# Two-layer image block: channel attention, gated depthwise FFN, axial linear attention

A Trainium2 kernel in Tile, and a series of changes to it. Each change is traced through the code, then its result is given.

The kernel runs in stages that hand data on through the DRAM tiles `projd`, `td`, `yd`, `xmd` and `hd`. In `stage_c2` a loop over 64 channel pairs and pairs of images loads `gate` and `val` windows of 32 rows, with even and odd pixels in separate 64-partition halves, and TensorE applies the depthwise kernels as banded matmuls. Each sum lives in one `mm` tile of 2 KiB, one PSUM bank out of six under that tag. One 128-row matmul, `full`, opens a bank, and 64-row matmuls from `parts` add the remaining taps. ScalarE then takes Gelu of the gate, VectorE multiplies it by the value into `ys`, and DMAs store it in `yd`; the scheduler places semaphores from the dependences between accesses to tiles, and `tick` is a VectorE read that stands between two groups of matmuls on a value bank.

## The inputs

The reference program's inputs, by name, type and shape:

~~~text
x: float32 [4, 64, 256, 256]
L0_conv_ln1_w: float32 [64]
L0_conv_ln1_b: float32 [64]
L0_conv_in_proj_w: float32 [64, 64]
L0_conv_qkv_w: float32 [96, 32]
L0_conv_qkv_dw: float32 [96, 1, 3, 3]
L0_conv_out_proj_w: float32 [64, 64]
L0_conv_temperature: float32 [4, 1, 1]
L0_conv_attn_scales: float32 [4]
L0_conv_gate_w1: float32 [16, 32]
L0_conv_gate_b1: float32 [16]
L0_conv_gate_w2: float32 [1, 16]
L0_conv_gate_b2: float32 [1]
L0_conv_lgce_pre_w: float32 [32, 32]
L0_conv_lgce_pre_b: float32 [32]
L0_conv_lgce_post_w: float32 [32, 32]
L0_conv_lgce_post_b: float32 [32]
L0_conv_cbam_m1w: float32 [8, 1, 4]
L0_conv_cbam_m1b: float32 [8, 1]
L0_conv_cbam_m2w: float32 [8, 4, 1]
L0_conv_cbam_m2b: float32 [8, 4]
L0_conv_cbam_spw: float32 [8, 1, 4]
L0_conv_cbam_spb: float32 [8, 1]
L0_conv_ln2_w: float32 [64]
L0_conv_ln2_b: float32 [64]
L0_conv_ffn_in_w: float32 [256, 64]
L0_conv_dw3_w: float32 [192, 1, 3, 3]
L0_conv_dw5_w: float32 [64, 1, 5, 5]
L0_conv_ffn_out_w: float32 [64, 128]
L0_conv_fft_W: float32 [64, 1, 1, 8, 5]
L1_conv_row_wq: float32 [4, 64]
L1_conv_row_bq: float32 [4]
L1_conv_row_wk: float32 [4, 64]
L1_conv_row_bk: float32 [4]
L1_conv_row_wv: float32 [64, 64]
L1_conv_row_bv: float32 [64]
L1_conv_row_wo: float32 [64, 64]
L1_conv_row_bo: float32 [64]
L1_conv_col_wq: float32 [4, 64]
L1_conv_col_bq: float32 [4]
L1_conv_col_wk: float32 [4, 64]
L1_conv_col_bk: float32 [4]
L1_conv_col_wv: float32 [64, 64]
L1_conv_col_bv: float32 [64]
L1_conv_col_wo: float32 [64, 64]
L1_conv_col_bo: float32 [64]
L1_conv_rn_g: float32 [64]
L1_conv_rn_b: float32 [64]
L1_conv_cn_g: float32 [64]
L1_conv_cn_b: float32 [64]
L1_conv_fn_g: float32 [64]
L1_conv_fn_b: float32 [64]
L1_conv_w1: float32 [256, 64]
L1_conv_b1: float32 [256]
L1_conv_w2: float32 [64, 256]
L1_conv_b2: float32 [64]
~~~

## The kernel

This version passes the check below. Parts that the changes do not touch are left out, as marked.

~~~python
from contextlib import ExitStack
import numpy as np
import concourse.bass as bass
import concourse.tile as tile
from concourse import mybir
from concourse._compat import with_exitstack
F32 = mybir.dt.float32
AF = mybir.ActivationFunctionType
ALU = mybir.AluOpType
AX = mybir.AxisListType
C, H, W = 64, 256, 256
HW = H * W
NPAIR = H // 2
EPS = 1e-5
LN_S = 1.0 / C
STEP3 = (((1, 1),), ((-1, 0),))
STEP5 = (((-1, 0), (1, 0), (1, 1)), ((-1, 1), (1, 1), (-1, 0)))
def _prep(a):
    f = np.float32
    P = {}
    grp = "k"
    def put(name, v, rows=None):
        v = np.asarray(v, f)
        P[name] = grp, v.reshape(v.shape[0] if rows is None else rows, -1)
    def bd(m, n):
        m = np.asarray(m)
        out = np.zeros((n, m.shape[0], n, m.shape[1]), f)
        for i in range(n):
            out[i, :, i, :] = m
        return out.reshape(n * m.shape[0], n * m.shape[1])
    def col(v, n):
        return np.tile(np.asarray(v).reshape(-1), n)[:, None]
# ... lines 33 to 51 left out
    for j in range(4):
        for po in (0, 1):
            dy = j - po
            if 0 <= dy <= 2:
                for dx in range(3):
                    qa[j, :, dx, po, :] = qkv[:64].T
                    qd[j, :, dx, po, :] = dwq[:64, dy, dx][None, :]
                    vd[:, dx, (0, 1, 3)[dy]] = dwq[64:, dy, dx]
    put("qkA", qa, 128)
    put("qkD", qd, 128)
    g1 = np.zeros((128, 2, 16), f)
    for par in (0, 1):
        g1[64 + par * 32:96 + par * 32, par, :] = L0["gate_w1"].T
    put("g1T", g1)
    put("g1b", col(L0["gate_b1"], 8))
    g2 = np.zeros((8, 16, 8), f)
    for i in range(8):
        g2[i, :, i] = L0["gate_w2"][0]
# ... lines 70 to 83 left out
    put("presum", np.tile(pre.T, (2, 4)))
    m1 = np.zeros((8, 4, 4, 8, 4), f)
    sp = np.zeros((4, 8, 4, 4, 8, 4), f)
    for g in range(8):
        for c in range(4):
# ... lines 89 to 99 left out
    put("asc", np.tile(L0["attn_scales"][None, :], (32, 1)))
    opl = op[:, 32:].T
    put("oplr", np.tile(opl, (4, 1)))
    grp = "c"
    put("oplT", opl)
    put("opl2", np.tile(opl, (1, 2)))
    put("postw", np.tile(L0["lgce_post_w"], (1, 4)))
# ... lines 107 to 109 left out
    put("inT", np.tile(L0["ffn_in_w"].T, (2, 1)))
# ... lines 111 to 115 left out
    for k1 in range(8):
        for k2 in range(5):
            m1_, m2_ = (-k1) % 8, (-k2) % 8
            selfc = (m1_, m2_) == (k1, k2)
            if k2 in (0, 4) and m1_ < k1:
                continue
            th = 2 * np.pi * (k1 * yy + k2 * xx) / 8
            e = np.zeros(40)
            if k2 in (0, 4) and not selfc:
                e[k1 * 5 + k2] += 0.5
                e[m1_ * 5 + k2] += 0.5
            else:
                e[k1 * 5 + k2] = 1.0
            for fn in ((np.cos,) if selfc else (np.cos, np.sin)):
                ff.append(fn(th))
                fi.append(fn(th) * (1.0 if selfc else 2.0) / 64.0)
                cf.append(e)
    ff, fi, cf = np.array(ff), np.array(fi), np.array(cf)
    assert ff.shape == (64, 8, 8)
    put("eT", np.tile(cf, (2, 1)).T)
    put("dfw", np.tile(ff.reshape(64, 64).T, (2, 1)))
    put("dfi", np.tile(fi.reshape(64, 64), (2, 1)))
    put("rmask", (np.arange(8)[None, :] == p[:, None] % 64 // 8))
    put("jmask", (p[:, None] // 32 == np.arange(4)[None, :]))
    for n, ln in (("row", "rn"), ("col", "cn")):
        grp = "e" if n == "row" else "d"
        wqk = np.concatenate([L1[n + "_wq"], L1[n + "_wk"]], 0).T
        put(n + "wqk", bd(wqk, 2))
        put(n + "wqk1", wqk)
        put(n + "bqk", np.tile(np.concatenate([L1[n + "_bq"], L1[n + "_bk"]])[None, :], (128, 1)))
        wv = L1[n + "_wv"].reshape(4, 16, 64)
        put(n + "wv", np.concatenate([wv.transpose(1, 0, 2), np.zeros((16, 4, 1), f)], 2))
        put(n + "wvT", L1[n + "_wv"].T)
        put(n + "bv", L1[n + "_bv"].reshape(4, 16).T)
        put(n + "wo", L1[n + "_wo"].reshape(64, 4, 16).transpose(2, 1, 0))
        put(n + "bo", np.tile(L1[n + "_bo"][None, :], (128, 1)))
# ... lines 152 to 155 left out
    put("w1T", np.tile(L1["w1"].T, (2, 1)))
# ... lines 157 to 161 left out
    def band(k, dt, pi, po):
        n = k.shape[-1] // 2
        m = np.zeros((32, 2, 32, 2), f)
        dx = 2 * dt + pi - po
        if abs(dx) <= n:
            for dy in range(-n, n + 1):
                for r in range(max(0, -dy), min(32, 32 - dy)):
                    for c in (0, 1):
                        m[r + dy, c, r, c] = k[c, dy + n, dx + n]
        return m.reshape(64, 64)
    def bands(k, turned, steps):
        m = np.zeros((2, 64, 2 + len(steps[0]), 64), f)
        for pi in (0, 1):
            at = pi ^ turned
            for po in (0, 1):
                m[at, :, po] = band(k, 0, pi, po)
            for i, (dt, po) in enumerate(steps[pi]):
                m[at, :, 2 + i] = band(k, dt, pi, po)
        return m.reshape(128, -1)
    d3, d5 = L0["dw3_w"][:, 0], L0["dw5_w"][:, 0]
    fd = []
    for c in range(0, 128, 2):
        if c < 64:
            fd += [bands(d3[c:c + 2], 0, STEP3), bands(d3[128 + c:130 + c], 1, STEP3)]
        else:
            fd += [bands(d3[c:c + 2], i, STEP3) for i in (0, 1)] + [bands(d5[c - 64:c - 62], i, STEP5) for i in (0, 1)]
    fd = np.concatenate(fd, 1)
    off, wide = {}, {}
    for k, (g, v) in P.items():
        at = wide.get(g, 0)
        off[k] = (g, v.shape[0], at, v.shape[1])
        wide[g] = at + v.shape[1]
    packs = {g: np.zeros((128, n), f) for g, n in wide.items()}
    for k, (g, v) in P.items():
        _, r, o, n = off[k]
        packs[g][:r, o:o + n] = v
    return packs, off, fd
def _steps(*gens):
    live = [g for g in gens if g is not None]
    while live:
        live = [g for g in live if next(g, 0) is None]
@with_exitstack
def kernel_body(ctx: ExitStack, tc: tile.TileContext, x, packs, fd, out, off):
    nc = tc.nc
    B = x.shape[0]
    V, S, T, G, SY = nc.vector, nc.scalar, nc.tensor, nc.gpsimd, nc.sync
    const = ctx.enter_context(tc.tile_pool(name="const", bufs=1))
    ps = ctx.enter_context(tc.tile_pool(name="ps", bufs=6, space=bass.MemoryType.PSUM))
    dram = ctx.enter_context(tc.tile_pool(name="dram", bufs=1, space=bass.MemoryType.DRAM))
    def mm():
        return ps.tile([128, 512], F32, tag="mm", name="mm")
    def sm():
        return ps.tile([128, 512], F32, tag="sm", name="sm", bufs=2)
    def load_pack(pool, g):
        pk = pool.tile(list(packs[g].shape), F32, name="pack_" + g)
        SY.dma_start(pk, packs[g])
        def get(name):
            g_, r, o, n = off[name]
            assert g_ == g, name
            return pk[:r, o:o + n]
        return get
    K0 = load_pack(const, "k")
    ident = K0("ident")
    eps_t = const.tile([128, 1], F32, name="eps_t")
    V.memset(eps_t, EPS)
    projd = dram.tile([B, 64, H, W], F32, name="projd")
    td = dram.tile([B, 128, H, 2, 2, W // 2], F32, name="td")
    yd = dram.tile([B, 64, H, 2, 2, W // 2], F32, name="yd")
    xmd = dram.tile([B // 2, H // 8, 128, 16, 2 * C], F32, name="xmd")
    hd = dram.tile([B, H, 16, 16, C], F32, name="hd")
    def bc(ap, n):
        return ap.unsqueeze(2).to_broadcast([ap.shape[0], ap.shape[1], n])
    def mid_bc(ap, n):
        return ap.unsqueeze(1).to_broadcast([ap.shape[0], n, ap.shape[1]])
    def layernorm(pool, src, xc, g):
        s1 = pool.tile([128, g], F32, tag="ln_s", name="ln_s")
        V.tensor_reduce(s1, src, AX.X, ALU.add)
        V.scalar_tensor_tensor(xc, bc(s1, C), -LN_S, src, ALU.mult, ALU.add)
        sq = pool.tile([128, g, C], F32, tag="ln_sq", name="ln_sq")
        S.activation(sq, xc, AF.Square)
        s2 = pool.tile([128, g], F32, tag="ln_v", name="ln_v")
        V.tensor_reduce(s2, sq, AX.X, ALU.add)
        s3 = pool.tile([128, g], F32, tag="ln_d", name="ln_d")
        S.activation(s3, s2, AF.Sqrt, bias=eps_t, scale=LN_S)
        s4 = pool.tile([128, g], F32, tag="ln_r", name="ln_r")
        V.reciprocal(s4, s3)
        V.tensor_tensor(xc, xc, bc(s4, C), ALU.mult)
    KL = load_pack(const, "l")
    sumA = const.tile([128, B], F32, name="sumA")
    gsum = const.tile([8, B, 16], F32, name="gsum")
    gram2 = [const.tile([128, 64], F32, name=f"gram{b}") for b in range(B)]
    wc = [const.tile([128, 3, 64], F32, name=f"wc{b}") for b in range(B)]
    cw = [const.tile([128, 1], F32, name=f"cw{b}") for b in range(B // 2)]
    spw = [const.tile([128, 128], F32, name=f"spw{b}") for b in range(B // 2)]
    thr = [const.tile([128, 1], F32, name=f"thr{b}") for b in range(B // 2)]
    xv = x.rearrange("b c (t two) w -> b two c t w", two=2)
    def stage_a():
        NS = H // 16
        with tc.tile_pool(name="pa", bufs=2) as pa, tc.tile_pool(name="pa1", bufs=1) as pk:
            K = load_pack(pk, "a")
            win = pk.tile([128, 128], F32, name="win")
# ... lines 263 to 265 left out
            bin_ = pk.tile([128, 1], F32, name="bin_")
            V.tensor_copy(bin_, t[:, 0:1])
            wqk = pk.tile([128, 3, 128], F32, name="wqk")
            V.tensor_tensor(wqk.rearrange("p a b -> p (a b)"), K("qkA"), K("qkD"), ALU.mult)
            sacc = [pk.tile([128, 4 * NS], F32, name=f"sacc{b}") for b in range(B)]
            pjs = {}
            def load(b, s):
                xs = pa.tile([128, 8, W], F32, name="xs")
                for par in (0, 1):
                    SY.dma_start(xs[par * 64:(par + 1) * 64], xv[b, par, :, 8 * s:8 * s + 8, :])
                return xs
            def a1(b, s, xs):
                pj = pa.tile([128, 8, W], F32, name="pj", bufs=4)
                pjs[b, s] = pj
                xps = []
                for hf in (0, 1):
                    xp = pa.tile([128, 16, C], F32, name="xp")
                    for k in (0, 1):
                        tp = mm()
                        for i in range(4):
                            ii = hf * 8 + k * 4 + i
                            T.transpose(tp[:, i * 128:(i + 1) * 128], xs[:, ii // 2, (ii % 2) * 128:(ii % 2) * 128 + 128], ident)
                        S.copy(xp[:, k * 8:(k + 1) * 8, :].rearrange("p a c -> p (a c)"), tp)
                    xn = pa.tile([128, 16, C], F32, name="xn")
                    layernorm(pa, xp, xn, 16)
                    xps.append(xn)
                    yield
                for hf in (0, 1):
                    xn = xps[hf]
                    xT = pa.tile([128, 1024], F32, name="xT")
                    for k in (0, 1):
# ... lines 297 to 302 left out
                    for k in (0, 1):
                        pr = mm()
                        T.matmul(pr, win, xT[:, k * 512:(k + 1) * 512], start=True, stop=True)
                        n = (s * 2 + hf) * 2 + k
                        S.activation(pj[:, hf * 4 + k * 2:hf * 4 + k * 2 + 2, :].rearrange("p a c -> p (a c)"), pr, AF.Identity,
                                     bias=bin_, accum_out=sacc[b][:, n:n + 1])
                    yield
# ... lines 310 to 317 left out
                hs = pa.tile([128, 512], F32, name="hs")
# ... lines 319 to 322 left out
                gj = pa.tile([8, 512], F32, name="gj")
                S.activation(gj, zp[:8, :], AF.Sigmoid, bias=K("g2b"), accum_out=gsum[:, b, s:s + 1])
            def a2(b, s, gram):
                pj = pjs[b, s]
                gp = pa.tile([128, 8, W + 2], F32, name="gp")
                G.memset(gp[:, :, 0:1], 0.0)
                G.memset(gp[:, :, W + 1:W + 2], 0.0)
                cs = slice(1, W + 1)
                SY.dma_start(gp[32:96, :, cs], pj[64:128])
                SY.dma_start(gp[0:32, 1:8, cs], pj[96:128, 0:7])
                SY.dma_start(gp[96:128, 0:7, cs], pj[64:96, 1:8])
                if s > 0:
                    SY.dma_start(gp[0:32, 0:1, cs], pjs[b, s - 1][96:128, 7:8])
                else:
                    G.memset(gp[0:32, 0:1, :], 0.0)
                if s < NS - 1:
# ... lines 339 to 343 left out
                def fin(qs, i):
                    tq = mm()
                    for k in range(4):
                        T.transpose(tq[:, k * 128:(k + 1) * 128], qs[:, k * 128:(k + 1) * 128], ident)
                    qT = pa.tile([128, 512], F32, name="qT")
                    V.tensor_copy(qT, tq)
                    return qT, i
                def acc(qT, i):
                    for k in range(4):
                        T.matmul(gram[:, :128], qT[:, k * 128:(k + 1) * 128], qT[:, k * 128:(k + 1) * 128],
                                 start=(s == 0 and i == 0 and k == 0), stop=(s == NS - 1 and i == 3 and k == 3))
                for i in range(4):
# ... lines 356 to 358 left out
                    qs = pa.tile([128, 512], F32, name="qs")
# ... lines 360 to 376 left out
    with tc.tile_pool(name="pst", bufs=2) as p, tc.tile_pool(name="pst1", bufs=1) as p1:
        K = load_pack(p1, "s")
        vt = p1.tile([32, 12, 32], F32, name="vt")
        V.tensor_tensor(vt, mid_bc(K("vA"), 12), bc(K("vD"), 32), ALU.mult)
        gs = p.tile([8, 1], F32, name="gs")
# ... lines 382 to 384 left out
        dk = p1.tile([32, 1], F32, name="dk")
        V.tensor_scalar(dk, t[:32, 0:1], 8.0 / (B * HW), 1.0, ALU.mult, ALU.max)
        asc = p1.tile([32, 1], F32, name="asc")
        V.tensor_reduce(asc, K("asc"), AX.X, ALU.add)
        for b in range(B):
            t = mm()
            T.matmul(t[:64, :64], K("fold"), gram2[b], start=True, stop=True)
            gm = p.tile([64, 64], F32, name="gm")
            V.tensor_copy(gm, t[:64, :64])
            dg = p.tile([64, 64], F32, name="dg")
            V.tensor_tensor(dg, gm, ident[:64, :64], ALU.mult)
            n2 = p.tile([64, 1], F32, name="n2")
            V.tensor_reduce(n2, dg, AX.X, ALU.add)
            nr = p.tile([64, 1], F32, name="nr")
            V.tensor_scalar(n2, n2, 1e-24, None, ALU.max)
            S.activation(nr, n2, AF.Sqrt)
            ri = p.tile([64, 1], F32, name="ri")
            V.reciprocal(ri, nr)
            n1 = p.tile([64, 64], F32, name="n1")
# ... lines 404 to 406 left out
            nn = p.tile([64, 64], F32, name="nn")
            V.tensor_scalar(nn, t[:64, :64], ri, None, ALU.mult)
            am = p.tile([32, 32], F32, name="am")
            V.tensor_tensor(am, nn[0:32, 32:64], K("hb"), ALU.mult)
            at = p.tile([32, 8], F32, name="at")
            V.tensor_reduce(at, am.rearrange("p (h d) -> p d h", h=4), AX.X, ALU.add)
            V.tensor_scalar(at, at, K("temp"), None, ALU.mult)
            gt = p.tile([32, 8, 8], F32, name="gt")
            V.tensor_tensor(gt, mid_bc(at, 8), bc(at, 8), ALU.is_gt)
            kp = p.tile([32, 8], F32, name="kp")
            V.tensor_reduce(kp, gt, AX.X, ALU.add)
            V.tensor_scalar(kp, kp, 1.0, dk, ALU.add, ALU.is_le)
            mx = p.tile([32, 1], F32, name="mx")
            V.tensor_reduce(mx, at, AX.X, ALU.max)
            V.tensor_scalar(at, at, mx, None, ALU.subtract)
            ex = p.tile([32, 8], F32, name="ex")
            S.activation(ex, at, AF.Exp)
            V.tensor_tensor(ex, ex, kp, ALU.mult)
            sx = p.tile([32, 1], F32, name="sx")
            V.tensor_reduce(sx, ex, AX.X, ALU.add)
            rx = p.tile([32, 1], F32, name="rx")
            V.reciprocal(rx, sx)
            V.tensor_scalar(ex, ex, rx, asc, ALU.mult, ALU.mult)
            pb = p.tile([32, 4, 8], F32, name="pb")
# ... lines 431 to 433 left out
            eb = p.tile([32, 64], F32, name="eb")
# ... lines 435 to 442 left out
            po_ = p.tile([128, 1], F32, name="po_")
# ... lines 444 to 446 left out
            h1 = p.tile([128, 1], F32, name="h1_")
# ... lines 448 to 453 left out
    def local_resp(pool, b, L4, n, acc=None):
        pre = pool.tile([128, n], F32, tag="pre", name="pre")
        sw = pool.tile([128, n], F32, tag="sw", name="sw")
# ... lines 457 to 470 left out
    def load_local(pool, pr, rows, n):
        L4 = pool.tile([128, n * W], F32, tag="L4", name="L4")
        for k in range(4):
            r = rows[k // 2]
            SY.dma_start(L4[k * 32:(k + 1) * 32], projd[2 * pr + k % 2, 32:64, r:r + n, :].rearrange("c u w -> c (u w)"))
        return L4
    with tc.tile_pool(name="pb", bufs=3) as p:
        for pr in range(B // 2):
            rs = p.tile([128, 16], F32, name="rs")
# ... lines 480 to 483 left out
            rt = p.tile([128, 1], F32, name="rt")
# ... lines 485 to 488 left out
    def attn_weights(pool, n, K):
        w = pool.tile([128, 16], F32, name=n + "_w")
        V.tensor_scalar(w, K(n + "wqk"), K(n + "g2"), None, ALU.mult)
        bb = pool.tile([64, 128], F32, name="bb")
# ... lines 493 to 495 left out
        bq = pool.tile([128, 8], F32, name=n + "_bq")
        V.tensor_tensor(bq, t[:, :8], K(n + "bqk"), ALU.add)
        wa = pool.tile([16, 4, 65], F32, name="wa")
# ... lines 499 to 506 left out
        gt = pool.tile([65, 256], F32, name=n + "_gt")
        V.tensor_scalar(gt, t[:65, :256], K(n + "g1"), None, ALU.mult)
        return w, bq, gt
    def feature(pool, u, shape):
        e = pool.tile(shape, F32, tag="fe", name="fe")
        V.tensor_scalar(e, u, 0.0, None, ALU.min)
        S.activation(e, e, AF.Exp)
        return e
    def mix(pool, zT, gt, qsum):
        t = mm()
        T.matmul(t[:, :256], zT, gt, start=True, stop=True)
        qr = pool.tile([128, 1], F32, tag="qr", name="qr")
        V.reciprocal(qr, qsum)
        hm = pool.tile([128, 4], F32, tag="hm", name="hm")
        V.tensor_scalar(hm, K0("hmask"), qr, 256.0, ALU.mult, ALU.mult)
        m4 = pool.tile([128, 4, 64], F32, tag="m4", name="m4")
        V.tensor_tensor(m4, t[:, :256].rearrange("p (h e) -> p h e", h=4), bc(hm, 64), ALU.mult)
        m = pool.tile([128, 64], F32, tag="mx_m", name="mx_m")
        V.tensor_reduce(m, m4.rearrange("p h e -> p e h"), AX.X, ALU.add)
        return m
    def stage_c1():
        NS = H // 8
        with ExitStack() as cs:
            p = cs.enter_context(tc.tile_pool(name="pc", bufs=2))
            p1 = cs.enter_context(tc.tile_pool(name="pc1", bufs=1))
            K = load_pack(p1, "c")
# ... lines 533 to 535 left out
            pw = p1.tile([128, 128], F32, name="pw")
# ... lines 537 to 541 left out
            bx = p1.tile([128, 1], F32, name="bx")
# ... lines 543 to 545 left out
            def load(pr, s):
                L4 = load_local(p, pr, (8 * s, 8 * s + 4), 4)
                gps = []
                for i in (0, 1):
                    gp = p.tile([128, 8, W], F32, tag="gp", name="gp", bufs=3)
                    pg = projd[2 * pr + i]
                    SY.dma_start(gp[32:96], pg[:, 8 * s:8 * s + 8])
                    lo = 1 if s == 0 else 0
                    SY.dma_start(gp[0:32, lo:8], pg[0:32, 8 * s - 1 + lo:8 * s + 7])
                    hi = 7 if s == NS - 1 else 8
                    SY.dma_start(gp[96:128, 0:hi], pg[0:32, 8 * s + 1:8 * s + 1 + hi])
                    if lo:
                        G.memset(gp[0:32, 0:1, :], 0.0)
                    if hi == 7:
                        G.memset(gp[96:128, 7:8, :], 0.0)
                    gps.append(gp)
                xs = p.tile([128, 8, W], F32, name="xs")
                SY.dma_start(xs, xf[pr * 128:(pr + 1) * 128, 8 * s:8 * s + 8])
                ld[pr, s] = xs, L4, gps
            def front(pr, s):
# ... lines 566 to 570 left out
                mk = p.tile([128, 1024], F32, name="mk", bufs=1)
# ... lines 572 to 574 left out
                xm = p.tile([128, 16, 2, 8, 8], F32, name="xm", bufs=1)
                for ra in (0, 1):
                    ts = [(r, mm()) for r in (ra, ra + 2)]
                    for r, t in ts:
                        tv = t.rearrange("p (y w) -> p y w", y=2)
                        for dx in (1, 0, 2):
                            o, i_ = {0: (slice(1, W), slice(0, W - 1)), 1: (slice(0, W), slice(0, W)), 2: (slice(0, W - 1), slice(1, W))}[dx]
                            for i in (0, 1):
                                T.matmul(tv[i * 64:(i + 1) * 64, :, o], wc[2 * pr + i][:, dx, :], gps[i][:, 2 * r:2 * r + 2, i_],
                                         start=(dx == 1), stop=False, skip_group_check=True)
                    for r, t in ts:
                        hf = r // 2
                        T.matmul(t, pw[hf * 64:(hf + 1) * 64, :], mk[hf * 64:(hf + 1) * 64, (r % 2) * 512:(r % 2) * 512 + 512],
                                 start=False, stop=True, skip_group_check=True)
                    yield
# ... lines 590 to 595 left out
                xmp = p.tile([128, 16, 2 * C], F32, name="xmp")
                xn = p.tile([128, 16, 2 * C], F32, name="xn")
                xns[pr, s] = xn
                for hf in (0, 1):
                    yield
                    for k in (2 * hf, 2 * hf + 1):
                        t = mm()
                        for i in range(4):
                            T.transpose(t[:, i * 128:(i + 1) * 128], xm[:, k * 4 + i].rearrange("p a y w -> p (a y w)"), ident)
                        S.copy(xmp[:, k * 4:k * 4 + 4].rearrange("p g c -> p (g c)"), t)
                    rows = slice(hf * 8, hf * 8 + 8)
                    layernorm(p, xmp[:, rows].rearrange("p g (a c) -> p (g a) c", a=2), xn[:, rows].rearrange("p g (a c) -> p (g a) c", a=2), 16)
                G.dma_start(xmd[pr, s], xmp)
            def back(pr, s):
                xn = xns.pop((pr, s))
                xl = p.tile([128, 8, W], F32, name="xl")
# ... lines 612 to 619 left out
                for hf in (0, 1):
                    tb = [p.tile([128, 16, 128], F32, tag="tb", name="tb", bufs=5) for b in (0, 1)]
                    for y in range(4):
                        for b in (0, 1):
                            t = mm()
                            T.matmul(t, inT[b * 64:(b + 1) * 64, hf * 128:(hf + 1) * 128],
                                     xl[b * 64:(b + 1) * 64, 2 * y:2 * y + 2].rearrange("p y (t h) -> p y h t", h=2), start=True, stop=True)
                            o = tb[b][:, 4 * y:4 * y + 4].rearrange("p f t -> p (f t)")
                            if b:
                                V.tensor_copy(o, t)
                            else:
                                S.copy(o, t)
                        if y % 2:
                            yield
                    for b in (0, 1):
                        for c in (0, 1):
                            G.dma_start(td[2 * pr + b, hf * 64:(hf + 1) * 64, 8 * s:8 * s + 8, c].rearrange("g y h t -> g y (h t)"),
                                        tb[b].rearrange("(g c) (y h) t -> c g y (h t)", c=2, h=2)[c])
            seq = [(pr, s) for pr in range(B // 2) for s in range(NS)]
            load(*seq[0])
            for n in range(len(seq) + 1):
                if n + 1 < len(seq):
                    load(*seq[n + 1])
                _steps(back(*seq[n - 1]) if n else None, front(*seq[n]) if n < len(seq) else None)
    stage_c1()
    def stage_c2():
        with ExitStack() as cs:
            p = cs.enter_context(tc.tile_pool(name="pe", bufs=2))
            NI, R0 = 9, 28
            N3, N5 = 192, 320
            NA, NB = 2 * N3, 2 * (N3 + N5)
            def band_load(b, g, turned, tag):
                t = p.tile([128, NI, 128], F32, tag=tag, name=tag, bufs=4)
                for h in (0, 1):
                    q = (h ^ turned) * 64
                    src = bass.AP(tensor=td.tensor, offset=td[b, g, 0, 0, h].offset, ap=[[W, 64], [2 * R0 * W, NI], [1, 128]])
                    SY.dma_start(t[q:q + 64], src)
                return t
            def weights(g):
                n, at = (NA, NA * g) if g < 32 else (NB, NA * 32 + NB * (g - 32))
                w = p.tile([128, NB], F32, name="w")
                SY.dma_start(w[:, :n], fd[:, at:at + n])
                return w
            def full(t, w, x_, i):
                T.matmul(t[:, :384], w[:, 0:128], x_[:, 3 * i:3 * i + 3, :], start=True, stop=False, skip_group_check=True)
            def part(t, w, x_, i, src, k, dt, po, last):
                o, i_ = (slice(0, 127), slice(1, 128)) if dt > 0 else (slice(1, 128), slice(0, 127))
                T.matmul(t[po * 64:(po + 1) * 64, :384].rearrange("p (n c) -> p n c", n=3)[:, :, o],
                         w[src * 64:(src + 1) * 64, 128 + k * 64:192 + k * 64],
                         x_[src * 64:(src + 1) * 64, 3 * i:3 * i + 3, i_], start=False, stop=last, skip_group_check=True)
            def parts(t, w, x_, i, turned, steps, stays, last):
                for j in (0, 1):
                    for pi in (1, 0):
                        ks = [k for k, (dt, po) in enumerate(steps[pi]) if (po == pi) == stays]
                        if j < len(ks):
                            part(t, w, x_, i, pi ^ turned, ks[j], *steps[pi][ks[j]], last and j == len(ks) - 1)
            units = [(g, b) for g in range(64) for b in range(B)]
            ld = {}
            def load(n):
                g, b = units[n]
                w = ld[n - 1][0] if b else weights(g)
                gate = band_load(b, g, 0 if g < 32 else n % 2, "gate")
                val = band_load(b, 64 + g, 1 if g < 32 else n % 2, "val")
                ld[n] = w, gate, val
            ys = {}
            load(0)
            load(1)
            for n in range(0, len(units), 2):
                for k in (n + 2, n + 3):
                    if k < len(units):
                        load(k)
                g = units[n][0]
                pair = [ld[n], ld[n + 1]]
                for k in (0, 1):
                    ys[k] = p.tile([128, NI, 128], F32, tag="y", name="y", bufs=4)
                w = pair[0][0]
                for i in range(3):
                    gt = [mm(), mm()]
                    vt = [mm(), mm()]
                    if g < 32:
                        wg, wv = [w[:, 0:N3]] * 2, [w[:, N3:NA]] * 2
                        for k in (0, 1):
                            full(gt[k], wg[k], pair[k][1], i)
                        for k in (0, 1):
                            full(vt[k], wv[k], pair[k][2], i)
                        for k in (0, 1):
                            parts(gt[k], wg[k], pair[k][1], i, 0, STEP3, False, True)
                            parts(vt[k], wv[k], pair[k][2], i, 1, STEP3, False, True)
                    else:
                        wg = [w[:, k * N3:(k + 1) * N3] for k in (0, 1)]
                        wv = [w[:, 2 * N3 + k * N5:2 * N3 + (k + 1) * N5] for k in (0, 1)]
                        for k in (0, 1):
                            full(vt[k], wv[k], pair[k][2], i)
                        for k in (0, 1):
                            parts(vt[k], wv[k], pair[k][2], i, k, STEP5, True, False)
                        tick = p.tile([128, 2], F32, name="tick")
                        for k in (0, 1):
                            V.tensor_copy(tick[:, k:k + 1], vt[k][:, 0:1])
# ... lines 718 to 721 left out
                        for k in (0, 1):
                            parts(vt[k], wv[k], pair[k][2], i, k, STEP5, False, True)
                    for k in (0, 1):
                        ge = p.tile([128, 384], F32, name="ge", bufs=4)
                        S.activation(ge, gt[k][:, :384], AF.Gelu)
                        V.tensor_tensor(ys[k][:, 3 * i:3 * i + 3, :].rearrange("p n c -> p (n c)"), ge, vt[k][:, :384], ALU.mult)
                for k in (0, 1):
                    b = units[n + k][1]
                    for h in (0, 1):
                        dst = bass.AP(tensor=yd.tensor, offset=yd[b, g, 2, 0, h].offset, ap=[[W, 56], [2 * R0 * W, NI], [1, 128]])
                        G.dma_start(dst, ys[k][h * 64 + 4:h * 64 + 60])
                        for r, q, i in ((0, 0, 0), (254, 60, 8)):
                            SY.dma_start(yd[b, g, r:r + 2, :, h], ys[k][h * 64 + q:h * 64 + q + 4, i])
                    del ld[n + k]
    stage_c2()
    def stage_c3():
        NS = H // 8
        with ExitStack() as cs:
            p = cs.enter_context(tc.tile_pool(name="pf", bufs=2))
            p1 = cs.enter_context(tc.tile_pool(name="pf1", bufs=1))
            K = load_pack(p1, "e")
            t = mm()
            T.matmul(t[:, :64], K("eT"), K("fwT"), start=True, stop=True)
            fw = p1.tile([128, 64], F32, name="fw")
# ... lines 746 to 749 left out
            def load(pr, s):
                ya = []
                for b in (0, 1):
                    y = p.tile([128, 16, 128], F32, tag=f"ya{b}", name=f"ya{b}")
                    for c in (0, 1):
                        SY.dma_start(y.rearrange("(g c) (y h) t -> c g y (h t)", c=2, h=2)[c],
                                     yd[2 * pr + b, :, 8 * s:8 * s + 8, c].rearrange("g y h t -> g y (h t)"))
                    ya.append(y)
                xmp = p.tile([128, 16, 2 * C], F32, name="xmp")
                SY.dma_start(xmp, xmd[pr, s])
                ld[pr, s] = ya, xmp
            def first(pr, s, keep):
                ya, xmp = ld.pop((pr, s))
                zc = p.tile([128, 32, 8, 8], F32, name="zc", bufs=1)
# ... lines 764 to 770 left out
                zs = p.tile([128, 16, 2 * C], F32, name="zs", bufs=1)
# ... lines 772 to 778 left out
                xe = p.tile([128, 16, 2 * C], F32, name="xe")
                xn = p.tile([128, 16, 2 * C], F32, name="xr")
                for hf in (0, 1):
                    zh = zs[:, 8 * hf:8 * hf + 8].rearrange("p (n g) c -> p n (g c)", n=2)
                    ts = [mm(), mm()]
                    for pt in (0, 1):
# ... lines 785 to 787 left out
                    for pt in (0, 1):
                        f_ = p.tile([128, 512], F32, tag=f"fs{pt}", name=f"fs{pt}", bufs=1)
                        V.tensor_tensor(f_.rearrange("p (g c) -> p g c", c=C), ts[pt].rearrange("p (g c) -> p g c", c=C), mid_bc(fw, 8), ALU.mult)
                        fs.append(f_)
                    yield
                    ts = [mm(), mm()]
# ... lines 794 to 796 left out
                    for n in (0, 1):
                        r = slice(8 * hf + 4 * n, 8 * hf + 4 * n + 4)
                        V.tensor_tensor(xe[:, r].rearrange("p g c -> p (g c)"), ts[n], xmp[:, r].rearrange("p g c -> p (g c)"), ALU.add)
                    r = slice(8 * hf, 8 * hf + 8)
                    layernorm(p, xe[:, r].rearrange("p g (b c) -> p (g b) c", b=2), xn[:, r].rearrange("p g (b c) -> p (g b) c", b=2), 16)
                    yield
                keep.append((xe, xn))
            def second(pr, s, xe, xn):
                qk = sm()
                for k in range(4):
# ... lines 807 to 809 left out
                    xT = p.tile([128, 512], F32, name="xrT")
# ... lines 811 to 816 left out
                u = p.tile([128, 32, 8], F32, name="u", bufs=1)
                V.tensor_tensor(u, qk[:, :256].rearrange("p (a c) -> p a c", c=8), mid_bc(rbq, 32), ALU.add)
                e = feature(p, u, [128, 32, 8])
                f = p.tile([128, 32, 8], F32, name="f", bufs=1)
                V.scalar_tensor_tensor(f, u, 1.0, e, ALU.add, ALU.max)
                qx = p.tile([128, 32, 8, 4], F32, name="qx", bufs=1)
                kx = p.tile([128, 32, 8, 4], F32, name="kx", bufs=1)
# ... lines 824 to 826 left out
                fr = p.tile([128, 2, 8], F32, name="fr")
                V.tensor_reduce(fr, f.rearrange("p (j b) h -> p b h j", b=2), AX.X, ALU.add)
                qj = p.tile([128, 2, 2, 8, 4], F32, name="qj")
                kj = p.tile([128, 2, 8, 4], F32, name="kj")
# ... lines 831 to 840 left out
                rz = p.tile([64, 2], F32, name="rz")
                V.reciprocal(rz[:, 0:1], qs[:64, 1:2])
                qr = p.tile([128, 1], F32, name="qr_")
                V.tensor_copy(qr, qs[:, 0:1])
                zn = p.tile([64, 65], F32, name="zn")
# ... lines 846 to 849 left out
                qT = p.tile([128, 1024], F32, name="qTr", bufs=1)
# ... lines 851 to 859 left out
                zT = p.tile([65, 2, 64], F32, name="zT")
# ... lines 861 to 863 left out
                bdm = p.tile([128, 4, 64], F32, name="bdm")
# ... lines 865 to 867 left out
                h1 = p.tile([128, 2, 16, C], F32, name="h1", bufs=1)
# ... lines 869 to 888 left out
    def stage_d():
        with ExitStack() as cs:
            p = cs.enter_context(tc.tile_pool(name="pd", bufs=2))
            p1 = cs.enter_context(tc.tile_pool(name="pd1", bufs=1))
            K = load_pack(p1, "d")
            cwt, cbq, cgt = attn_weights(p1, "col", K)
            w1 = p1.tile([128, 256], F32, name="w1")
            V.tensor_scalar(w1, K("w1T"), K("fng"), None, ALU.mult)
            b1 = p1.tile([128, 2], F32, name="b1")
# ... lines 898 to 903 left out
            def load(b, g):
                h = p.tile([128, 32, 2, C], F32, name="h")
                for rh in (0, 1):
                    for j in (0, 1):
                        SY.dma_start(h[:, 16 * j:16 * j + 16, rh, :], hd[b, rh * 128:(rh + 1) * 128, :, 2 * g + j, :])
                return h
            def attn(h):
                xn = p1.tile([128, 32, 2, C], F32, name="xn")
# ... lines 912 to 915 left out
                for r in range(8):
# ... lines 917 to 919 left out
                    xT = p.tile([128, 512], F32, name="xT")
# ... lines 921 to 925 left out
                u = p1.tile([128, 64, 8], F32, name="u")
                V.tensor_tensor(u, qk.rearrange("p (a c) -> p a c", c=8), mid_bc(cbq, 64), ALU.add)
                e = feature(p1, u, [128, 64, 8])
                f = p1.tile([128, 2, 2, 32, 4], F32, name="f")
# ... lines 930 to 936 left out
                zz = p1.tile([128, 4, 64], F32, name="zz")
                for n in range(4):
# ... lines 939 to 941 left out
                    zm = p.tile([128, 8, 64], F32, name="zm")
# ... lines 943 to 949 left out
                z = p1.tile([128, 64], F32, name="z")
                V.tensor_reduce(z, zz.rearrange("p n e -> p e n"), AX.X, ALU.add)
                rz = p1.tile([128, 1], F32, name="rz")
                V.reciprocal(rz, qs[:, 1:2])
                zn = p1.tile([128, 65], F32, name="zn")
# ... lines 955 to 959 left out
                qT = p1.tile([128, 256], F32, name="qT")
# ... lines 961 to 964 left out
                zT = p1.tile([65, 128], F32, name="zT")
# ... lines 966 to 969 left out
                for n in range(4):
                    bdm = p.tile([128, 8, 64], F32, name="bdm")
# ... lines 972 to 978 left out
            def ffn(h, st, gi):
                xn = p1.tile([128, 32, 2, C], F32, name="xf")
                layernorm(p1, h.rearrange("p c a e -> p (c a) e"), xn.rearrange("p c a e -> p (c a) e"), 64)
                yield
                def first(r):
                    t = mm()
                    for i in range(4):
                        T.transpose(t[:, i * 128:(i + 1) * 128], xn[:, r * 4 + i].rearrange("p a e -> p (a e)"), ident)
                    xT = p.tile([128, 512], F32, name="xfT")
                    S.copy(xT, t)
                    return xT
                xT = first(0)
                for r in range(8):
                    yield
                    hg = []
                    for rh in (0, 1):
                        for i in (0, 1):
                            t = mm()
                            T.matmul(t, w1[rh * 64:(rh + 1) * 64, i * 128:(i + 1) * 128], xT[rh * 64:(rh + 1) * 64], start=True, stop=True)
                            g = p.tile([128, 512], F32, tag=f"hg{rh}{i}", name=f"hg{rh}{i}")
# ... lines 999 to 1014 left out
            for n in range(len(seq) + 1):
# ... lines 1016 to 1019 left out
                if n >= 1:
                    b, g = seq[n - 1]
                    if g % 2 == 0:
                        st = p.tile([128, 128, 64], F32, name="st")
# ... lines 1024 to 1031 left out
def kernel(**inputs):
# ... lines 1033 to 1041 left out
    ap = {n: nc.dram_tensor(n, v.shape, mybir.dt.from_np(v.dtype), kind="ExternalInput").ap() for n, v in arrays.items()}
    out = nc.dram_tensor("out_0_dram", x.shape, F32, kind="ExternalOutput").ap()
# ... lines 1044 to 1048 left out
~~~

## The check

Each version is built for the chip and then run in the instruction-level simulator with its race detector on. The run must end, and the outputs must be finite and agree with the reference within bounds. A version can fail by a data race (a PSUM bank conflict among them), a semaphore race, a deadlock, NaN or inf, wrong values, a read of memory that it has not written, or a refusal by the build. The simulator fills memory that was never written with NaN and refuses most reads of bytes that still belong to an earlier tile. Tile gives a tile its slot at its first write; tiles of one tag take their slots in the order in which the code first writes them, while other ready work may be reordered; a deadlock over slots is found when the kernel is built.

## Change 1, to the kernel above

~~~diff
--- before.py
+++ after.py
@@ -161,13 +161,13 @@
     put("fnb", L1["fn_b"][:, None])
     def band(k, dt, pi, po):
         n = k.shape[-1] // 2
-        m = np.zeros((32, 2, 32, 2), f)
+        m = np.zeros((2, 32, 2, 32), f)
         dx = 2 * dt + pi - po
         if abs(dx) <= n:
             for dy in range(-n, n + 1):
                 for r in range(max(0, -dy), min(32, 32 - dy)):
                     for c in (0, 1):
-                        m[r + dy, c, r, c] = k[c, dy + n, dx + n]
+                        m[c, r + dy, c, r] = k[c, dy + n, dx + n]
         return m.reshape(64, 64)
     def bands(k, turned, steps):
         m = np.zeros((2, 64, 2 + len(steps[0]), 64), f)
@@ -225,8 +225,8 @@
     eps_t = const.tile([128, 1], F32, name="eps_t")
     V.memset(eps_t, EPS)
     projd = dram.tile([B, 64, H, W], F32, name="projd")
-    td = dram.tile([B, 128, H, 2, 2, W // 2], F32, name="td")
-    yd = dram.tile([B, 64, H, 2, 2, W // 2], F32, name="yd")
+    td = dram.tile([B, 256, H, 2, W // 2], F32, name="td")
+    yd = dram.tile([B, 128, H, 2, W // 2], F32, name="yd")
     xmd = dram.tile([B // 2, H // 8, 128, 16, 2 * C], F32, name="xmd")
     hd = dram.tile([B, H, 16, 16, C], F32, name="hd")
     def bc(ap, n):
@@ -632,9 +632,7 @@
                         if y % 2:
                             yield
                     for b in (0, 1):
-                        for c in (0, 1):
-                            G.dma_start(td[2 * pr + b, hf * 64:(hf + 1) * 64, 8 * s:8 * s + 8, c].rearrange("g y h t -> g y (h t)"),
-                                        tb[b].rearrange("(g c) (y h) t -> c g y (h t)", c=2, h=2)[c])
+                        G.dma_start(td[2 * pr + b, hf * 128:(hf + 1) * 128, 8 * s:8 * s + 8], tb[b].rearrange("p (y h) t -> p y h t", h=2))
             seq = [(pr, s) for pr in range(B // 2) for s in range(NS)]
             load(*seq[0])
             for n in range(len(seq) + 1):
@@ -648,12 +646,16 @@
             NI, R0 = 9, 28
             N3, N5 = 192, 320
             NA, NB = 2 * N3, 2 * (N3 + N5)
+            tv = td.rearrange("b (g c) y h t -> b g h c y t", c=2)
+            yv = yd.rearrange("b (g c) y h t -> b g h c y t", c=2)
             def band_load(b, g, turned, tag):
                 t = p.tile([128, NI, 128], F32, tag=tag, name=tag, bufs=4)
+                v = tv[b, g]
                 for h in (0, 1):
                     q = (h ^ turned) * 64
-                    src = bass.AP(tensor=td.tensor, offset=td[b, g, 0, 0, h].offset, ap=[[W, 64], [2 * R0 * W, NI], [1, 128]])
-                    SY.dma_start(t[q:q + 64], src)
+                    for c in (0, 1):
+                        src = bass.AP(tensor=v.tensor, offset=v[h, c].offset, ap=[[W, 32], [R0 * W, NI], [1, 128]])
+                        SY.dma_start(t[q + c * 32:q + c * 32 + 32], src)
                 return t
             def weights(g):
                 n, at = (NA, NA * g) if g < 32 else (NB, NA * 32 + NB * (g - 32))
@@ -712,14 +714,13 @@
                             full(vt[k], wv[k], pair[k][2], i)
                         for k in (0, 1):
                             parts(vt[k], wv[k], pair[k][2], i, k, STEP5, True, False)
-                        tick = p.tile([128, 2], F32, name="tick")
-                        for k in (0, 1):
-                            V.tensor_copy(tick[:, k:k + 1], vt[k][:, 0:1])
+                        tick = p.tile([128, 1], F32, name="tick")
+                        V.tensor_copy(tick, vt[1][:, 0:1])
                         for k in (0, 1):
                             full(gt[k], wg[k], pair[k][1], i)
                         for k in (0, 1):
                             parts(gt[k], wg[k], pair[k][1], i, k, STEP3, False, True)
-                        for k in (0, 1):
+                        for k in (1, 0):
                             parts(vt[k], wv[k], pair[k][2], i, k, STEP5, False, True)
                     for k in (0, 1):
                         ge = p.tile([128, 384], F32, name="ge", bufs=4)
@@ -727,11 +728,14 @@
                         V.tensor_tensor(ys[k][:, 3 * i:3 * i + 3, :].rearrange("p n c -> p (n c)"), ge, vt[k][:, :384], ALU.mult)
                 for k in (0, 1):
                     b = units[n + k][1]
+                    v = yv[b, g]
                     for h in (0, 1):
-                        dst = bass.AP(tensor=yd.tensor, offset=yd[b, g, 2, 0, h].offset, ap=[[W, 56], [2 * R0 * W, NI], [1, 128]])
-                        G.dma_start(dst, ys[k][h * 64 + 4:h * 64 + 60])
-                        for r, q, i in ((0, 0, 0), (254, 60, 8)):
-                            SY.dma_start(yd[b, g, r:r + 2, :, h], ys[k][h * 64 + q:h * 64 + q + 4, i])
+                        for c in (0, 1):
+                            q = h * 64 + c * 32
+                            dst = bass.AP(tensor=v.tensor, offset=v[h, c, 2].offset, ap=[[W, 28], [R0 * W, NI], [1, 128]])
+                            G.dma_start(dst, ys[k][q + 2:q + 30])
+                            G.dma_start(v[h, c, 0:2], ys[k][q:q + 2, 0, :])
+                            G.dma_start(v[h, c, 254:256], ys[k][q + 30:q + 32, 8, :])
                     del ld[n + k]
     stage_c2()
     def stage_c3():
@@ -751,9 +755,7 @@
                 ya = []
                 for b in (0, 1):
                     y = p.tile([128, 16, 128], F32, tag=f"ya{b}", name=f"ya{b}")
-                    for c in (0, 1):
-                        SY.dma_start(y.rearrange("(g c) (y h) t -> c g y (h t)", c=2, h=2)[c],
-                                     yd[2 * pr + b, :, 8 * s:8 * s + 8, c].rearrange("g y h t -> g y (h t)"))
+                    SY.dma_start(y.rearrange("p (y h) t -> p y h t", h=2), yd[2 * pr + b, :, 8 * s:8 * s + 8])
                     ya.append(y)
                 xmp = p.tile([128, 16, 2 * C], F32, name="xmp")
                 SY.dma_start(xmp, xmd[pr, s])
~~~

The change stores `td` and `yd` by channel, reorders `band` and the transfers to match, reads only `vt[1]` into `tick`, and issues the last `vt` parts in order 1, 0. Two things are to be checked: whether the last parts on `vt[0]` stay ordered after its earlier parts without their own `tick` copy, and whether `band`, `band_load` and the `yd` writes agree on partition order.

For `vt[0]`, `turned` is 0. In the earlier parts, `pi` 0 goes from stationary rows 0-63 to output partitions 0-63. In the last parts, `pi` 1 with step `(-1, 0)` goes from rows 64-127 to the same partitions 0-63. The only instruction of another engine between the two groups is `V.tensor_copy(tick, vt[1][:, 0:1])`, which reads the other bank.

`for k in (1, 0)` names the pair on `vt[1]` first, and that pair waits for the copy. The pair on `vt[0]` shares no tile with the copy, and with the other pair only `w`, which both read, so no dependence joins them; it is ready without any wait, and ready work may be reordered ahead of held work. Row tile 64 can then write partitions 0-63 of `vt[0]` with nothing separating it from row tile 0's write. The Trainium skill ("PSUM — Partial Sum Buffer") leaves ordering such writes to software: a data race.

The layout agrees: `band` indexes by `c * 32 + r`, `band_load` fills `t[q + c * 32:q + c * 32 + 32]`, and the stores use `q = h * 64 + c * 32`.

Verdict: it fails with a data race.

Result: the version failed with a data race.

~~~text
PsumBankConflict: PSUM bank conflict (core 0): PE WRITE(mm_33873) and the earlier PE WRITE(mm_33873) both use PSUM bank 3, partitions 0-31, and nothing orders them: the earlier instruction is PE instruction #13163 and engine PE is only synchronized with PE instructions through #13144. PSUM collision: two Tensor Engine matmuls from different row tiles (stationary operands at SBUF partitions 0 and 64, tiling mode 64x64) write the same PSUM bank quadrant (partitions 0-63 and 0-63) without ordering. The PE array runs different row tiles of one tiling mode concurrently; on trn2 this is NRT error 1004 (PSUM_COLLISION) at 4 or more fp32 columns per matmul and silently wrong sums at 1-2 columns. Order the two with a semaphore wait, or put them on different banks. (neuron-cc's scheduler fences such pairs, in a pass concourse does not run; Tile serializes the accesses to each PSUM bank.)
[cut]
~~~

## Change 2, to the kernel above

~~~diff
--- before.py
+++ after.py
@@ -161,13 +161,13 @@
     put("fnb", L1["fn_b"][:, None])
     def band(k, dt, pi, po):
         n = k.shape[-1] // 2
-        m = np.zeros((32, 2, 32, 2), f)
+        m = np.zeros((2, 32, 2, 32), f)
         dx = 2 * dt + pi - po
         if abs(dx) <= n:
             for dy in range(-n, n + 1):
                 for r in range(max(0, -dy), min(32, 32 - dy)):
                     for c in (0, 1):
-                        m[r + dy, c, r, c] = k[c, dy + n, dx + n]
+                        m[c, r + dy, c, r] = k[c, dy + n, dx + n]
         return m.reshape(64, 64)
     def bands(k, turned, steps):
         m = np.zeros((2, 64, 2 + len(steps[0]), 64), f)
@@ -225,8 +225,8 @@
     eps_t = const.tile([128, 1], F32, name="eps_t")
     V.memset(eps_t, EPS)
     projd = dram.tile([B, 64, H, W], F32, name="projd")
-    td = dram.tile([B, 128, H, 2, 2, W // 2], F32, name="td")
-    yd = dram.tile([B, 64, H, 2, 2, W // 2], F32, name="yd")
+    td = dram.tile([B, 256, H, 2, W // 2], F32, name="td")
+    yd = dram.tile([B, 128, H, 2, W // 2], F32, name="yd")
     xmd = dram.tile([B // 2, H // 8, 128, 16, 2 * C], F32, name="xmd")
     hd = dram.tile([B, H, 16, 16, C], F32, name="hd")
     def bc(ap, n):
@@ -632,9 +632,7 @@
                         if y % 2:
                             yield
                     for b in (0, 1):
-                        for c in (0, 1):
-                            G.dma_start(td[2 * pr + b, hf * 64:(hf + 1) * 64, 8 * s:8 * s + 8, c].rearrange("g y h t -> g y (h t)"),
-                                        tb[b].rearrange("(g c) (y h) t -> c g y (h t)", c=2, h=2)[c])
+                        G.dma_start(td[2 * pr + b, hf * 128:(hf + 1) * 128, 8 * s:8 * s + 8], tb[b].rearrange("p (y h) t -> p y h t", h=2))
             seq = [(pr, s) for pr in range(B // 2) for s in range(NS)]
             load(*seq[0])
             for n in range(len(seq) + 1):
@@ -648,12 +646,16 @@
             NI, R0 = 9, 28
             N3, N5 = 192, 320
             NA, NB = 2 * N3, 2 * (N3 + N5)
+            tv = td.rearrange("b (g c) y h t -> b g h c y t", c=2)
+            yv = yd.rearrange("b (g c) y h t -> b g h c y t", c=2)
             def band_load(b, g, turned, tag):
                 t = p.tile([128, NI, 128], F32, tag=tag, name=tag, bufs=4)
+                v = tv[b, g]
                 for h in (0, 1):
                     q = (h ^ turned) * 64
-                    src = bass.AP(tensor=td.tensor, offset=td[b, g, 0, 0, h].offset, ap=[[W, 64], [2 * R0 * W, NI], [1, 128]])
-                    SY.dma_start(t[q:q + 64], src)
+                    for c in (0, 1):
+                        src = bass.AP(tensor=v.tensor, offset=v[h, c].offset, ap=[[W, 32], [R0 * W, NI], [1, 128]])
+                        SY.dma_start(t[q + c * 32:q + c * 32 + 32], src)
                 return t
             def weights(g):
                 n, at = (NA, NA * g) if g < 32 else (NB, NA * 32 + NB * (g - 32))
@@ -719,7 +721,7 @@
                             full(gt[k], wg[k], pair[k][1], i)
                         for k in (0, 1):
                             parts(gt[k], wg[k], pair[k][1], i, k, STEP3, False, True)
-                        for k in (0, 1):
+                        for k in (1, 0):
                             parts(vt[k], wv[k], pair[k][2], i, k, STEP5, False, True)
                     for k in (0, 1):
                         ge = p.tile([128, 384], F32, name="ge", bufs=4)
@@ -727,11 +729,14 @@
                         V.tensor_tensor(ys[k][:, 3 * i:3 * i + 3, :].rearrange("p n c -> p (n c)"), ge, vt[k][:, :384], ALU.mult)
                 for k in (0, 1):
                     b = units[n + k][1]
+                    v = yv[b, g]
                     for h in (0, 1):
-                        dst = bass.AP(tensor=yd.tensor, offset=yd[b, g, 2, 0, h].offset, ap=[[W, 56], [2 * R0 * W, NI], [1, 128]])
-                        G.dma_start(dst, ys[k][h * 64 + 4:h * 64 + 60])
-                        for r, q, i in ((0, 0, 0), (254, 60, 8)):
-                            SY.dma_start(yd[b, g, r:r + 2, :, h], ys[k][h * 64 + q:h * 64 + q + 4, i])
+                        for c in (0, 1):
+                            q = h * 64 + c * 32
+                            dst = bass.AP(tensor=v.tensor, offset=v[h, c, 2].offset, ap=[[W, 28], [R0 * W, NI], [1, 128]])
+                            G.dma_start(dst, ys[k][q + 2:q + 30])
+                            G.dma_start(v[h, c, 0:2], ys[k][q:q + 2, 0, :])
+                            G.dma_start(v[h, c, 254:256], ys[k][q + 30:q + 32, 8, :])
                     del ld[n + k]
     stage_c2()
     def stage_c3():
@@ -751,9 +756,7 @@
                 ya = []
                 for b in (0, 1):
                     y = p.tile([128, 16, 128], F32, tag=f"ya{b}", name=f"ya{b}")
-                    for c in (0, 1):
-                        SY.dma_start(y.rearrange("(g c) (y h) t -> c g y (h t)", c=2, h=2)[c],
-                                     yd[2 * pr + b, :, 8 * s:8 * s + 8, c].rearrange("g y h t -> g y (h t)"))
+                    SY.dma_start(y.rearrange("p (y h) t -> p y h t", h=2), yd[2 * pr + b, :, 8 * s:8 * s + 8])
                     ya.append(y)
                 xmp = p.tile([128, 16, 2 * C], F32, name="xmp")
                 SY.dma_start(xmp, xmd[pr, s])
~~~

The change stores `td` and `yd` by channel, makes `band` and the transfers channel-major, and issues the last `parts` on `vt` for `k` 1 before 0. Two things are to be checked: whether `band`, `band_load` and the `yd` stores and loads agree on every channel and row, and whether each `vt[k]`'s last parts still wait for its `tick` copy.

`m[c, r + dy, c, r]` makes weight rows and columns `c * 32 + r`. `tb[b]` partition `p` goes to channel `hf * 128 + p`, and `(g c)` splits that channel as `2 * g + c`. `band_load` puts channel `c` at `q + c * 32`, with row pitch `W`, which is 2 * 128 elements. Nine windows 28 rows apart end at 8 * 28 + 32 = 256. Stores cover 9 * 28 = 252 rows from row 2, plus rows 0-1 from window 0 and 254-255 from window 8, since 224 + 30 = 254. `ya` takes one channel per partition. Every row and channel agrees.

Each `vt[k]` has its own `V.tensor_copy(tick[:, k:k + 1], vt[k][:, 0:1])`. Column 0 lies in `slice(0, 127)`, the output of the last two earlier parts; matmuls complete in program order (the Trainium skill, "TensorE: Matmul & The Clock Gate"), so the copy follows all four. The last parts write the bank that the copy reads, and dependences are kept per bank, so both pairs wait, whichever `k` is named first.

Verdict: it passes the check.

Result: the version passed the check.

## Change 3, on top of change 2

~~~diff
--- before.py
+++ after.py
@@ -680,8 +680,8 @@
             def load(n):
                 g, b = units[n]
                 w = ld[n - 1][0] if b else weights(g)
-                gate = band_load(b, g, 0 if g < 32 else n % 2, "gate")
-                val = band_load(b, 64 + g, 1 if g < 32 else n % 2, "val")
+                gate = band_load(b, g, 0, "gate")
+                val = band_load(b, 64 + g if g < 32 else 64 + g, 1 if g < 32 else 0, "val")
                 ld[n] = w, gate, val
             ys = {}
             load(0)
@@ -721,7 +721,7 @@
                             full(gt[k], wg[k], pair[k][1], i)
                         for k in (0, 1):
                             parts(gt[k], wg[k], pair[k][1], i, k, STEP3, False, True)
-                        for k in (1, 0):
+                        for k in (0, 1):
                             parts(vt[k], wv[k], pair[k][2], i, k, STEP5, False, True)
                     for k in (0, 1):
                         ge = p.tile([128, 384], F32, name="ge", bufs=4)
~~~

The change loads `gate` and `val` with a fixed `turned` of 0 for `g` of 32 and above, and issues the last `vt` parts in order 0, 1. Two things are to be checked: whether the half order in `gate` and `val` matches the weights and `turned` value used for each `k`, and whether each `vt[k]`'s last parts follow its `tick` copy.

For `g` of 32 and above, `fd` holds `bands(..., i, ...)` for `i` 0 and 1, and `wg[k]`, `wv[k]` pick `i` equal to `k`. With `turned` 1, `at = pi ^ turned` puts the coefficients for odd pixels in rows 0-63 and those for even pixels in rows 64-127; `parts` with `k` 1 takes `src` as `pi ^ 1`. `band_load` now gets 0 for both tiles, so `q = (h ^ turned) * 64` puts even pixels in partitions 0-63.

For `k` 0 this matches. For `k` 1, the odd `n`, `full` multiplies even pixels by the tap `dx` = 1 and odd pixels by the tap `dx` = 0 when it forms an even output. Gate and value are both wrong for every `g` from 32 to 63 in the second image of each pair.

Each `vt[k]` keeps its `tick` copy between its two groups of parts, and the order 0, 1 touches separate banks, so the matmuls stay ordered. They add the wrong products, which Gelu and the multiply carry into `ys` and `yd`.

Verdict: it gives wrong values.

Result: the version gave wrong values.

~~~text
output 0 (4, 64, 256, 256): relative error 7.604e-01 (under 2e-2 is asked for); farthest at (1, 11, 20, 140): -19.448122024536133 for 5.052777290344238
~~~
